# A change to a kernel

A Trainium2 kernel in Tile. Each change is traced through the code before it is run; then its result is given, and at the end why.

## The inputs

From the reference program:

~~~python
kernel_name = 'mk_gnn_resnorm_d2_gnn_128_5eb4c0'
~~~

The reference program's inputs, by name, type and shape:

~~~text
x: float32 [32768, 128]
src: int32 [524288]
dst: int32 [524288]
L0_gnn_eps: float32 []
L0_gnn_W_loc1: float32 [128, 256]
L0_gnn_b_loc1: float32 [256]
L0_gnn_W_loc2: float32 [256, 128]
L0_gnn_b_loc2: float32 [128]
L0_gnn_g1: float32 [128]
L0_gnn_beta1: float32 [128]
L0_gnn_Wq: float32 [128, 128]
L0_gnn_bq: float32 [128]
L0_gnn_Wk: float32 [128, 128]
L0_gnn_bk: float32 [128]
L0_gnn_Wv: float32 [128, 128]
L0_gnn_bv: float32 [128]
L0_gnn_Wo: float32 [128, 128]
L0_gnn_bo: float32 [128]
L0_gnn_g2: float32 [128]
L0_gnn_beta2: float32 [128]
L0_gnn_Wf1: float32 [128, 256]
L0_gnn_bf1: float32 [256]
L0_gnn_Wf2: float32 [256, 128]
L0_gnn_bf2: float32 [128]
L0_gnn_g3: float32 [128]
L0_gnn_beta3: float32 [128]
L1_gnn_Wq: float32 [128, 128]
L1_gnn_bq: float32 [128]
L1_gnn_keys: float32 [512, 128]
L1_gnn_values: float32 [512, 128]
L1_gnn_ln_w: float32 [128]
L1_gnn_ln_b: float32 [128]
~~~

## The kernel

This version passes the check below. Parts that the changes do not touch are left out, as marked.

~~~python
from contextlib import ExitStack
import concourse.bass as bass
import concourse.tile as tile
from concourse import mybir
from concourse.bass import ds
from concourse.masks import make_identity
from concourse._compat import with_exitstack
F32 = mybir.dt.float32
# ... lines 9 to 14 stand in the diff
DVE = mybir.EngineType.DVE
PSUM = bass.MemoryType.PSUM
P = 128
D = 128
BLK = 512
NCH = BLK // P
H = 8
DH = 16
T_STEPS = 3
# ... lines 24 to 29 stand in the diff
GW = 16
# ... lines 31 to 37 stand in the diff
ROW = 3 * D
VECS = (
    "L0_gnn_b_loc2", "L0_gnn_g1", "L0_gnn_beta1", "L0_gnn_bq", "L0_gnn_bk", "L0_gnn_bv",
# ... lines 41 to 44 left out
def sorted_keys(tc, sp, pp, key, spare, ident, iota, done=0):
# ... lines 46 to 49 left out
    bufs = [key, spare]
# ... lines 51 to 69 left out
        hi, lo = s[:, :, 1, :], s[:, :, 0, :]
# ... lines 71 to 78 left out
    def turn(pattern):
        s, d = bufs
        for g in range(CB // 4):
            yield BANK
            ps = pp.tile([P, 4, P], F32, name="turn", tag="m")
            for c in range(4):
                o = (4 * g + c) * P
                nc.tensor.transpose(ps[:, c, :], s[:, o:o + P], ident)
            part = d[:, 4 * g * P:4 * (g + 1) * P].rearrange("p (c q) -> p c q", c=4)
            if pattern is None:
                nc.scalar.copy(part, ps)
            else:
                nc.vector.tensor_tensor(part, ps, pattern[:, None, :].to_broadcast([P, 4, P]), OP.mult)
            yield 512 / 900
        bufs.reverse()
# ... lines 94 to 111 left out
    bufs = [key, spare]
    def stage(j, width, flip=False):
        s, d = (t[:, :width].rearrange("p (a h b) -> p a h b", h=2, b=1 << j) for t in bufs)
        hi, lo = s[:, :, 1, :], s[:, :, 0, :]
# ... lines 116 to 129 left out
    lo, hi = key[:, (1 << m) - (1 << k):1 << m], key[:, 1 << m:][:, ::-1]
# ... lines 131 to 150 left out
        self.ident, self.iota, self.lane_f = ident, iota, lane_f
        self.NW = 2 * P
# ... lines 153 to 156 left out
        self.begin = pool.tile([P, self.NW + 1], F32, name=f"begin_{name}")
        self.at = pool.tile([P, 2], I32, name=f"at_{name}")
# ... lines 159 to 177 left out
            nc.vector.tensor_scalar(part, raw["src"][:, c:c + CH], P - 1, 7, op0=OP.bitwise_and,
                                    op1=OP.logical_shift_left)
# ... lines 180 to 182 left out
            nc.vector.scalar_tensor_tensor(t[:, c:c + CH].bitcast(I32), raw["dst"][:, c:c + CH], P - 1, up,
                                           op0=OP.bitwise_and, op1=OP.bitwise_or)
            yield CH / 1200
        return t
    def sort(self, pool, pp, t, spare, lane, done=0):
# ... lines 188 to 201 left out
        some = pool.tile([P, self.NS], F32, name="some")
# ... lines 203 to 212 left out
        tc, nc, NW, NS, SUB, n = self.tc, self.tc.nc, self.NW, self.NS, self.SUB, self.n
        with tc.tile_pool(name=f"so_w{self.name}", bufs=1) as wp:
# ... lines 215 to 240 left out
            ps = pp.tile([P, P], F32, name="at", tag="m")
# ... lines 242 to 268 left out
                ps = pp.tile([P, P], F32, name="at", tag="m")
# ... lines 270 to 274 left out
        tc, nc, NW, n = self.tc, self.tc.nc, self.NW, self.n
        C = NT // P
        begin = self.begin
        with tc.tile_pool(name=f"so_o{self.name}", bufs=2) as wp, \
# ... lines 279 to 332 left out
                lo = wp.tile([P, 2, P], F32, name="lo")
# ... lines 334 to 350 left out
    nc.vector.tensor_scalar(dst, dst, n, None, op0=OP.logical_shift_left)
# ... lines 352 to 360 left out
class Grid:
    NBAD = 12
    PADL = 1 << 10
    NC2 = 2 * KS + OW + SH
    Q = 2 * P * KS
    OL = OV * P
    LOW = (1 << Order.WSHIFT) - 1
    def __init__(self, tc, main, over, dram, pool):
        self.tc, self.main, self.over = tc, main, over
        NW = 2 * P
# ... lines 371 to 377 stand in the diff
        self.groups = pool.tile([P, P // GW], F32, name="groups")
        self.earlier = pool.tile([P, P], F32, name="earlier")
# ... lines 380 to 391 left out
    def share(self, pp, pool, keys, others, n, bad, slot, shared):
        nc = self.tc.nc
        L = SH * P
# ... lines 395 to 397 left out
        ps = pp.tile([P, 1], F32, name="sh_off", tag="m")
        nc.tensor.matmul(ps, self.earlier, over, start=True, stop=True)
# ... lines 400 to 436 left out
        ps = pp.tile([P, SH, G], F32, name="sh_sum", tag="m")
# ... lines 438 to 443 left out
        ps = pp.tile([P, len(srcs), P], F32, name="turn", tag="m")
# ... lines 445 to 450 left out
        tile, whole = dst
# ... lines 452 to 465 left out
        nc.vector.tensor_tensor_scan(rank, same, same, 0.0, op0=OP.mult, op1=OP.add)
        yield n / 560
    def build(self, pp):
# ... lines 469 to 472 left out
        NW = 2 * P
        LW = self.over.F // 2
        one = WL / 900
        two = WL / 1700
        three = WL / 660 * WAIT
        with tc.tile_pool(name="gr", bufs=1) as sp:
            self.group_consts(sp)
            at = self.NBAD - 4
            ramp = sp.tile([P, WL], F32, name="ramp")
# ... lines 482 to 493 left out
            for h in range(2):
                with tc.tile_pool(name=f"gr_h{h}", bufs=1) as hp:
# ... lines 496 to 572 left out
                    with tc.tile_pool(name=f"gr_c{h}", bufs=1) as ap:
                        slot = ap.tile([P, NC2, P], BF16, name="slot")
# ... lines 575 to 694 left out
                        row = ap.tile([P, 2, KS, P], BF16, name="row")
                        for g in range(2):
                            for r in range(0, KS, 3):
                                yield from self.turned(pp, [va[:, g, r + j, :] for j in range(3)],
                                            slot[:, g * KS + r:g * KS + r + 3, :])
                                yield from self.turned(pp, [vb[:, g, r + j, :] for j in range(3)], row[:, g, r:r + 3, :])
                        nc.sync.dma_start(
                            mine["slot"].rearrange("p (c w) -> p c w", c=NC2)[:, :, h * P:(h + 1) * P], slot)
                        nc.sync.dma_start(
                            mine["row"].rearrange("p (g h f) -> p g h f", g=2, h=2)[:, :, h, :],
                            row.rearrange("p g r w -> p g (r w)"))
                        half = ap.tile([P, KS, 2, P], BF16, name="half")
# ... lines 707 to 713 stand in the diff
    def build_more(self, lane, pp):
        tc, nc, OL = self.tc, self.tc.nc, self.OL
        over = self.over
        with tc.tile_pool(name="mo_s", bufs=1) as sp:
# ... lines 718 to 724 left out
        L = OL + P
        with tc.tile_pool(name="mo", bufs=1) as sp:
            slot = sp.tile([P, OW + SH, 2, P], BF16, name="slot")
# ... lines 728 to 731 left out
            for h in range(2):
                words.append(sp.tile([P, L], I32, name=f"word{h}"))
# ... lines 734 to 780 left out
        with tc.tile_pool(name="gr_b", bufs=1) as sp, tc.tile_pool(name="gr_bp", bufs=1, space=PSUM) as pp:
# ... lines 782 to 789 left out
def tile_gnn_resnorm(ctx: ExitStack, tc: tile.TileContext, a: dict, out: bass.AP):
# ... lines 791 to 793 left out
    NB = N // BLK
    NW = N // P
# ... lines 796 to 799 left out
    def dram(name, shape, dt=F32):
        return nc.dram_tensor(name, shape, dt, kind="Internal").ap()
# ... lines 802 to 809 left out
    def one(ap):
        return ap.rearrange("p o d -> p (o d)")
    cp = ctx.enter_context(tc.tile_pool(name="consts", bufs=1))
    ident = cp.tile([P, P], F32, name="ident")
# ... lines 814 to 835 left out
    b1 = [half[:, k:k + 1] for k in range(2)]
# ... lines 837 to 903 left out
        ps = pp.tile([P, NCH, P], F32, name="tr")
# ... lines 905 to 909 left out
        nc.vector.tensor_reduce(nm, s, AX.X, OP.max, negate=True)
        pr = wp.tile([P, BLK], F32, name="pr", bufs=AHEAD + 2)
        nc.scalar.activation(pr, s, AF.Exp, bias=nm, accum_out=sums)
        return pr
    def transposed(pp, pr, pt):
        ps = pp.tile([P, NCH, P], F32, name="tr")
# ... lines 916 to 918 left out
    def layer_norm_steps(wp, y, o, scale=None, shift=None):
# ... lines 920 to 938 left out
    def layer_norm(wp, y, o, scale=None, shift=None):
# ... lines 940 to 952 left out
    def mlp(wp, pp, hT, w1, bias1, w2, extra=None):
# ... lines 954 to 958 left out
        ps = pp.tile([P, BLK], F32, name="mm")
# ... lines 960 to 963 left out
        tiles = [pool.tile([P, width], F32, name=f"rows{k}") for k in range(8)]
# ... lines 965 to 969 left out
        with tc.tile_pool(name="deg", bufs=1) as wp:
            some = wp.tile([P, NW], F32, name="some")
# ... lines 972 to 980 left out
        with tc.tile_pool(name="any_s", bufs=1) as sp, tc.tile_pool(name="any_t", bufs=2, space=PSUM) as pp:
# ... lines 982 to 997 left out
        with tc.tile_pool(name="l0", bufs=1) as bp:
# ... lines 999 to 1003 left out
                    tc.tile_pool(name="l0_seg", bufs=4, space=PSUM) as p_g:
                g_tiles = gather_tiles(gp, D + 1)
                for i in blocks(2):
                    for step in segment_tiles(i, "dst", a["x"], agg, wp, g_tiles, p_g, D + 1):
# ... lines 1008 to 1023 left out
                    uT = wp.tile([P, BLK], F32, name="uT")
                    nc.vector.scalar_tensor_tensor(uT, ps, v["L0_gnn_b_loc2"], xT, op0=OP.add, op1=OP.add)
# ... lines 1026 to 1064 left out
    def layer1_any():
        order_any("src")
        with tc.tile_pool(name="l1", bufs=1) as bp:
            agg = bp.tile([P, NW, D], F32, name="agg1")
            for step_t in range(T_STEPS):
# ... lines 1070 to 1080 left out
                        steps = segment_tiles(i, "src", nx_d[step_t], agg, wp, g_tiles, p_g, D)
                        t = {}
                        def project():
                            ps = transpose_block(p_tr, xb, "x")
                            xT = wp.tile([P, BLK], F32, name="xT")
                            nc.scalar.copy(xT, ps)
                            ps = p_s.tile([P, BLK], F32, name="s")
                            nc.tensor.matmul(ps, w["WqT"], xT, start=True, stop=True)
                            t["q"] = wp.tile([P, BLK], F32, name="qT")
                            nc.scalar.activation(t["q"], ps, AF.Identity, bias=v["L1_gnn_bq"])
                            t["part"] = wp.tile([P, NCH, D], F32, name="part")
# ... lines 1092 to 1094 left out
                            sums = wp.tile([P, 1], F32, name="sums", bufs=4)
# ... lines 1096 to 1105 left out
                            nc.vector.scalar_tensor_tensor(t["part"][:, c, :], xb[:, c, :], 0.4, ret,
                                                           op0=OP.mult, op1=OP.add)
# ... lines 1108 to 1110 left out
                with tc.tile_pool(name=f"up_w{step_t}", bufs=2) as wp:
                    for i in blocks(UNROLL):
                        part = wp.tile([P, NCH, D], F32, name="part")
# ... lines 1114 to 1136 left out
    SL = 2 * KS * P
    slots_d = [[dram(f"slots{t}{h}", (P, NW, KS * ROW), BF16) for h in range(2)] for t in range(2)]
    rows_d = [dram(f"rows{t}", (N, ROW + 2 * (t == T_STEPS)), BF16) for t in range(T_STEPS + 1)]
    pick_d = dram("pick", (NW, P, SL), FP8)
    gc = {}
    def grid_consts(pool):
        gc["iota1"] = pool.tile([P, P], BF16, name="iota1")
        nc.vector.tensor_scalar(gc["iota1"], iota, 1.0, None, op0=OP.add)
        gc["lane1"] = pool.tile([P, 1], F32, name="lane1")
        nc.vector.tensor_scalar(gc["lane1"], lane_f, 1.0, None, op0=OP.add)
        gc["down"] = pool.tile([P, P], BF16, name="down")
        nc.vector.tensor_copy(gc["down"], gc["lane1"].to_broadcast([P, P]))
        gc["ident"] = pool.tile([P, P], BF16, name="ident_b")
        nc.vector.tensor_copy(gc["ident"], ident)
# ... lines 1151 to 1156 left out
    def ramp_in_psum(pool):
        t = pool.tile([P, P], BF16, name="ramp_p")
        nc.tensor.transpose(t, gc["down"], gc["ident"])
        return t
    class Exchange:
# ... lines 1162 to 1167 stand in the diff
        def load_tables(self, pool):
            self.slot = pool.tile([P, NW, NC2, 2], BF16, name="slot")
            with tc.tile_pool(name="slot_l", bufs=1) as lp:
                t = lp.tile([P, NC2, NW], BF16, name="slot_1")
                nc.sync.dma_start(t.rearrange("p c w -> p (c w)"), self.grid["slot"])
# ... lines 1173 to 1178 left out
        def split_steps(self, wp, b, x, rest):
# ... lines 1180 to 1183 left out
            def end():
                nc.vector.tensor_sub(r[:, :, 2, :], rest, r[:, :, 1, :])
                nc.sync.dma_start(kept_of(self.table, b), flat(t))
# ... lines 1187 to 1189 left out
        def split(self, wp, b, x, rest):
            t, steps = self.split_steps(wp, b, x, rest)
# ... lines 1192 to 1194 left out
        def known_pick(self, wp, w):
            pick = wp.tile([P, SL], FP8, name="pick", bufs=3)
            nc.sync.dma_start(pick, pick_d[w])
            return pick
        def pick(self, wp, pp, tag, w):
            pick = wp.tile([P, SL], FP8, name="pick", bufs=3)
            for j in range(SL // BLK):
                nc.vector.tensor_scalar(pick[:, j * BLK:(j + 1) * BLK], self.listed_row(pp, tag, w, j), gc["lane1"],
                                        None, op0=OP.is_equal, saturate=False)
            return pick
        def listed_row(self, pp, tag, w, j):
            ps = pp.tile([P, BLK], F32, name="row_p", tag=tag)
# ... lines 1207 to 1223 stand in the diff
                o = (2 * m + j) * P
                nc.tensor.matmul(ps[:, j, :ROW], pick[:, o:o + P], r, start=True, stop=True)
            if m == 0:
                st["y"] = wp.tile([P, 2, KS, ROW], BF16, name="y_o")
            y = st["y"]
            dst = y.rearrange("p h r d -> p (h r) d")[:, 2 * m:2 * m + 2, :]
            (nc.vector.tensor_copy if to_dve else nc.scalar.copy)(dst, ps[:, :, :ROW])
# ... lines 1231 to 1233 left out
        def fetch(self, wp, i, bufs):
            y = wp.tile([P, 2, KS, ROW], BF16, name="y_i", bufs=bufs)
            nc.sync.dma_start(y.rearrange("p h r d -> p h (r d)"),
                              self.slots[i // P][i % P].rearrange("(h p) f -> p h f", p=P))
            def listed(n, index, name, bufs):
                g = wp.tile([P, n, self.width], BF16, name=name, bufs=bufs)
                for k in range(n):
                    nc.gpsimd.indirect_dma_start(out=g[:, k, :], out_offset=None, in_=self.table,
                                                 in_offset=bass.IndirectOffsetOnAxis(ap=index[:, k:k + 1], axis=0))
                return g
            g = listed(OW, self.other[:, i, :], "listed", bufs)
            if i % GW == 0:
                self.common = listed(SH, self.shared[:, i // GW, :], "common", 2)
            return y, g, self.common
# ... lines 1248 to 1263 left out
    class Sums:
        def __init__(self, ex, wp, p_g, ramp, lead, early=1):
# ... lines 1266 to 1277 left out
        def steps(self, i, close, extra=()):
            st = {}
            def begin():
                self.ask(i + self.lead)
                st["ps"] = self.p_g.tile([P, ROW + 1], F32, name="seg")
            def end():
                del self.got[i], self.oh[i]
                close(st["ps"])
            adds = [lambda k=k: self.ex.add(st["ps"], self.oh[i], self.got[i], k) for k in range(NC2)]
            out = [begin, adds[0], lambda: self.hot(i + self.early)]
            extra = list(extra)
            for k in range(1, NC2):
                out.append(adds[k])
# ... lines 1291 to 1297 stand in the diff
        qb = gp.tile([P, 2], F32, name="qb")
        kb = gp.tile([P, 2], F32, name="kb")
        at = gp.tile([P, 1], I32, name="at_i")
        for o in range(2):
            nc.vector.tensor_scalar(qs[:, o:o + 1], par[o], DH ** -0.5, None, op0=OP.mult)
            nc.vector.tensor_mul(qb[:, o:o + 1], qs[:, o:o + 1], v["L0_gnn_bq"])
            nc.vector.tensor_scalar(at, lane, 31, None, op0=OP.bitwise_and)
            nc.vector.tensor_scalar(kb[:, o:o + 1], at, float(xr[o]), None, op0=OP.is_equal)
# ... lines 1306 to 1316 left out
        vx = [gp.tile([P, NCH, H // 2, 4, DH], F32, name=f"vx{i}") for i in range(2)]
        for t in vx:
            nc.vector.memset(t[:, :, :, 1:3, :], 1.0)
        st = {}
        def pair():
            return pp.tile([P, 2, BLK], F32, name="s", tag="s")
        def one_bank():
# ... lines 1324 to 1336 stand in the diff
            for c in range(NCH):
                nc.tensor.transpose(ps[:, c * P:(c + 1) * P], xb[:, c, :], ident)
            t["xT"] = wp.tile([P, BLK], F32, name="xaT", bufs=3)
            nc.scalar.copy(t["xT"], ps)
        def project(b, n):
            t = st[b]
            ps = one_bank()
            nc.tensor.matmul(ps, w[{"q": "Wq", "k": "Wk"}[n]], t["xT"], start=True, stop=True)
            for o in range(2):
                t[n, o] = wp.tile([P, BLK], F32, name=f"{n}{o}")
                if n == "q":
                    nc.scalar.activation(t[n, o], ps, AF.Identity, bias=qb[:, o:o + 1], scale=qs[:, o:o + 1])
                else:
                    nc.scalar.activation(t[n, o], ps, AF.Identity, bias=kb[:, o:o + 1], scale=par[o])
        def project_v(b):
            t = st[b]
            t["ps"] = ps = one_bank()
            for c in range(NCH):
                nc.tensor.matmul(ps[:, c * P:(c + 1) * P], t["xT"][:, c * P:(c + 1) * P], w["Wv"],
                                 start=True, stop=True)
        def place_v(b):
            t = st[b]
            t["v"] = vx[b % 2]
            for o in range(2):
                nc.vector.tensor_tensor(
                    t["v"][:, :, :, 3 * o, :],
                    t["ps"].rearrange("p (c s o e) -> p c s o e", c=NCH, o=2, e=DH)[:, :, :, o, :],
                    bv.rearrange("p (s o e) -> p s o e", o=2, e=DH)[:, None, :, o, :]
                    .to_broadcast([P, NCH, H // 2, DH]), OP.add)
        def scores(b, o, c, i):
            t = st[b]
            t["two", i] = ps = pair()
            for s in (2 * i, 2 * i + 1):
                nc.tensor.matmul(ps[:, s % 2, :], t["q", o][32 * s:32 * s + 32, c * P:(c + 1) * P],
                                 t["k", o][32 * s:32 * s + 32, :], start=True, stop=True)
        def maxima(b, o, c, i):
            m = mx[o].rearrange("p c (s z) -> p c s z", z=32)
            nc.vector.tensor_reduce(m[:, c, 2 * i:2 * i + 2, xr[o]], st[b].pop(("two", i)), AX.X, OP.max, negate=True)
        def lower(b, o):
            st[b]["ps"] = ps = one_bank()
            for c in range(NCH):
# ... lines 1378 to 1384 stand in the diff
            ps = pair()
            for s in (2 * i, 2 * i + 1):
# ... lines 1387 to 1393 stand in the diff
            if c == 0:
                t["o"] = p_pv.tile([P, BLK], F32, name="pv")
            for s in range(4):
                nc.tensor.matmul(t["o"][32 * s:32 * s + 32, :],
                                 t["v"][:, c, s, 2 * o:2 * o + 2, :].rearrange("p z e -> p (z e)"),
# ... lines 1399 to 1411 stand in the diff
            t = st[b]
            t["ps"] = one_bank()
            for c in range(NCH):
                nc.tensor.matmul(t["ps"][:, c * H // 2:(c + 1) * H // 2], t["sum"][:, c * P:(c + 1) * P], pick1[o],
                                 start=True, stop=True)
        def inverse(b, o):
            t = st[b]
            if o == 0:
                t["rec"] = wp.tile([P, NCH, H // 2, 2], F32, name="arec")
            nc.vector.reciprocal(t["rec"][:, :, :, o],
                                 t["ps"][:, :NCH * H // 2].rearrange("p (c s) -> p c s", c=NCH))
            if o == 1:
                t["wide"] = wp.tile([P, NCH * H, DH], F32, name="awide", bufs=1)
                nc.scalar.copy(t["wide"], t["rec"].rearrange("p c s o -> p (c s o)").unsqueeze(2)
                               .to_broadcast([P, NCH * H, DH]))
        def swapped(b):
            t = st[b]
            t["ps"] = one_bank()
            for c in range(NCH):
                nc.tensor.matmul(t["ps"][:, c * P:(c + 1) * P],
                                 t["wide"][:, c * H:(c + 1) * H, :].rearrange("p h e -> p (h e)"), ident,
                                 start=True, stop=True)
        def scaled(b):
            t = st[b]
            nc.vector.tensor_tensor(t["val"], t["val"], t["ps"], OP.mult)
        def out_of(b):
            t = st[b]
            t["ps"] = one_bank()
            nc.tensor.matmul(t["ps"], w["Wo"], t["val"], start=True, stop=True)
        def finish(b):
            t = st.pop(b)
            wT = wp.tile([P, BLK], F32, name="aT", bufs=1)
            nc.vector.scalar_tensor_tensor(wT, t["ps"], v["L0_gnn_bo"], t["xT"], op0=OP.add, op1=OP.add)
# ... lines 1445 to 1457 stand in the diff
                    first.append(lambda: attend(b, o, k // 2 - 1))
# ... lines 1459 to 1465 stand in the diff
                if k == 1 and nxt:
                    first.append(lambda: project(b + 1, "q"))
                if k == 3 and nxt:
                    first.append(lambda: project(b + 1, "k"))
                if k == 5 and nxt:
                    first.append(lambda: project_v(b + 1))
                    then.append(lambda: place_v(b + 1))
                if k == 7 and pre:
                    first.append(lambda: summed(b - 1, 1))
                    then.append(lambda: inverse(b - 1, 1))
            else:
                if k == 1 and pre:
                    first.append(lambda: swapped(b - 1))
                    then.append(lambda: scaled(b - 1))
                if k == 3 and pre:
                    first.append(lambda: out_of(b - 1))
                    then.append(lambda: finish(b - 1))
# ... lines 1483 to 1489 stand in the diff
            b, o = begin_of(p)
            for k in range(8):
                yield lambda k=k: weights(b, o, *divmod(k, 2))
                at = ahead(p, k)
                if at:
                    yield lambda at=at: scores(*at)
                first, then = between(p, k)
                yield from first
                if at:
# ... lines 1499 to 1516 stand in the diff
        def tile(self, shape, dt, name, tag):
            return self.pool.tile(shape, dt, name=name, tag=self.tag)
    def spread_x():
        ex = Exchange("dst", slots_d[1], rows_d[T_STEPS])
        with tc.tile_pool(name="l0r", bufs=1) as gp, tc.tile_pool(name="l0e", bufs=2) as wp, \
                tc.tile_pool(name="l0e_p", bufs=2, space=PSUM) as p_k, \
                tc.tile_pool(name="l0e_e", bufs=3, space=PSUM) as p_e:
            grid_consts(gp)
            ex.load_rows(gp)
            xb, rows, ends, picks, bands, y = {}, {}, {}, {}, {}, {}
# ... lines 1527 to 1535 left out
            def row_of(w):
                if w < NW:
                    bands[w] = wp.tile([P, SL], BF16, name="band")
# ... lines 1539 to 1544 left out
                        nc.vector.tensor_scalar(picks[w], bands.pop(w), gc["lane1"], None, op0=OP.is_equal)
                elif w < NW:
                    if j == 0:
                        picks[w] = wp.tile([P, SL], FP8, name="pick")
                    nc.vector.tensor_scalar(picks[w][:, j * BLK:(j + 1) * BLK], ex.listed_row(p_k, "row_p", w, j),
                                            gc["lane1"], None, op0=OP.is_equal, saturate=False)
# ... lines 1551 to 1560 left out
            with tc.manual_schedule():
# ... lines 1562 to 1569 left out
                for w in range(NW):
# ... lines 1571 to 1576 left out
                    for m in range(KS):
                        ex.spread(wp, p_e, "exp", w, picks[w], rows[b][:, c, :], m, y, m == 2 or (m == 5 and w % 2))
                        if m % 2:
                            pick(w + 1, m // 2)
# ... lines 1581 to 1583 left out
                for _ in more["steps"] or ():
                    pass
    def layer0_grid():
# ... lines 1587 to 1634 stand in the diff
                load(0)
                for b in range(NB + 1):
                    rest = local(b - 1, prev) if b else []
                    if b == NB:
# ... lines 1639 to 1642 left out
                    st = {"x": xs.pop(b), "h": wp.tile([P, NCH, D], F32, name="hn")}
                    def close(ps, c, b=b, st=st):
# ... lines 1645 to 1648 left out
                        nc.scalar.copy(degs[:, b * NCH + c:b * NCH + c + 1], ps[:, ROW:])
                    steps = []
# ... lines 1651 to 1664 stand in the diff
        c12 = cp.tile([P, 1], F32, name="c12g")
        nc.vector.tensor_add(c12, c1, c2)
        with tc.tile_pool(name="ff_w", bufs=3) as wp, tc.tile_pool(name="ff_mm", bufs=6, space=PSUM) as p_mm:
            for b in range(NB):
                wT = wp.tile([P, BLK], F32, name="wT")
                nc.sync.dma_start(wT, attn_d[b])
                uT = wp.tile([P, BLK], F32, name="uT")
                nc.sync.dma_start(uT, u_d[b])
# ... lines 1673 to 1682 left out
    def layer1_grid(v_d, s3, c3):
        exs = [Exchange("src", slots_d[t % 2], rows_d[t]) for t in range(T_STEPS)]
        with tc.tile_pool(name="l1g", bufs=1) as gp:
# ... lines 1686 to 1701 left out
                def turn():
                    ps = p_tr.tile([P, NCH, P], F32, name="tr")
                    for c in range(NCH):
                        nc.tensor.transpose(ps[:, c, :], st["v"][:, c * P:(c + 1) * P], ident)
                    nc.vector.tensor_add(st["x0"], st["x0"], ps)
# ... lines 1707 to 1734 left out
                def project():
                    ps = p_tr.tile([P, NCH, P], F32, name="tr")
                    for c in range(NCH):
                        nc.tensor.transpose(ps[:, c, :], st["x"][:, c, :], ident)
                    st["xT"] = wp.tile([P, BLK], F32, name="xT")
                    nc.scalar.copy(st["xT"], ps.rearrange("p c n -> p (c n)"))
# ... lines 1741 to 1751 left out
                def scores(c):
                    if c == 0:
                        st["pt"] = wp.tile([P, NCH, BLK], F32, name="pt")
                        st["sums"] = wp.tile([P, NCH], F32, name="sums")
                    s = p_s.tile([P, BLK], F32, name="s")
                    nc.tensor.matmul(s, st["q"][:, c * P:(c + 1) * P], keysT, start=True, stop=True)
                    st["pr", c] = softmax_rows(wp, s, st["sums"][:, c:c + 1])
                def turn(c):
                    ps = p_tr.tile([P, NCH, P], F32, name="tr")
                    for k in range(NCH):
                        nc.tensor.transpose(ps[:, k, :], st["pr", c][:, k * P:(k + 1) * P], ident)
                    nc.scalar.copy(st["pt"][:, :, c * P:(c + 1) * P], ps)
# ... lines 1764 to 1808 left out
                def begin():
                    ask_part(t, b + 1, wp)
                    st["part"], *st["x1"] = parts.pop(b)
                    st["x"] = wp.tile([P, NCH, D], F32, name="xn", bufs=5)
# ... lines 1813 to 1823 left out
            def finish(b, st, wp):
                def prepare():
                    st["x2"] = wp.tile([P, NCH, D], F32, name="x2")
                    st["o"] = wp.tile([P, NCH, D], F32, name="o")
                    st["a"] = layer_norm_steps(wp, st["x"], st["x2"], ln_w, ln_b)
                    st["b"] = layer_norm_steps(wp, st["x2"], st["o"])
                    st["a"][0]()
                def sum_up():
                    st["a"][1]()
                    nc.vector.tensor_add(st["x2"], st["x2"], st["x1"][0])
                def end():
                    st["b"][1]()
                    nc.scalar.dma_start(rows_of(out, b), st["o"])
                return [prepare, sum_up, lambda: st["b"][0](), end]
# ... lines 1838 to 1864 left out
            with tc.tile_pool(name="l1w", bufs=2) as wp, \
# ... lines 1866 to 1868 left out
                    tc.tile_pool(name="l1_tr", bufs=1, space=PSUM) as p_tr:
# ... lines 1870 to 1889 left out
            with tc.tile_pool(name="l1z", bufs=2) as wp, \
                    tc.tile_pool(name="l1z_r", bufs=1, space=PSUM) as p_r, \
                    tc.tile_pool(name="l1z_seg", bufs=4, space=PSUM) as p_g:
# ... lines 1893 to 1905 left out
    grid = Grid(tc, by_dst, by_src, dram, cp)
    flag = cp.tile([1, 1], I32, name="flag")
    def prologue(pp):
        with tc.tile_pool(name="so_k", bufs=1) as kp:
# ... lines 1910 to 1916 left out
        yield from grid.build(pp)
    with tc.tile_pool(name="atg", bufs=1) as gp, tc.tile_pool(name="ata", bufs=2) as ap, \
            tc.tile_pool(name="at_s", bufs=3, space=PSUM) as p_s, \
            tc.tile_pool(name="at_pv", bufs=1, space=PSUM) as p_pv, \
# ... lines 1921 to 1927 stand in the diff
                quota += SHARE
                while edges is not None and quota > 0 and (f or us != BANK):
# ... lines 1930 to 1932 left out
                    elif us < 0:
                        quota = (2 * us + 1) * SHARE
# ... lines 1935 to 1937 left out
                pass
    spread_x()
# ... lines 1940 to 1945 stand in the diff
        with tc.tile_pool(name="gc", bufs=1) as pool:
            grid_consts(pool)
            degs = pool.tile([P, NW], F32, name="degs")
# ... lines 1949 to 1975 left out
~~~

## The check

Each version is built for the chip and then run in the instruction-level simulator with its race detector on. The run must end, and the outputs must be finite and agree with the reference within bounds. A version can fail by a data race, a semaphore race, a deadlock, NaN or inf, wrong values, a read of memory that it has not written, or a refusal by the build. The simulator fills memory that was never written with NaN and refuses most reads of bytes that still belong to an earlier tile. Tile gives a tile its slot at its first write; tiles of one tag take their slots in the order in which the code first writes them, while other ready work may be reordered; a deadlock over slots is found when the kernel is built. The race detector takes semaphore waits and drains, with what follows from them, as order. Queue order serves between TensorE's matmuls and transposes, except in the row-tile case below; on another engine it does not order a compute instruction's write after an earlier compute instruction's read, whatever the distance. It also counts as data races, when nothing orders them, two engines on one PSUM bank and 32-partition quadrant, reads included; two matmuls from different row tiles of one tiling mode into one bank and quadrant; and two Pool instructions in which different Q7 cores both read or both write the same 16 partitions, the cores being counted from each operand's start partition. A wait on an engine's compute instruction covers its earlier compute instructions. Most reads of SBUF or PSUM bytes last written under another tensor's name are refused, padding included.

## Change 1, to the kernel above

~~~diff
--- before.py
+++ after.py
@@ -9,6 +9,7 @@
 I32 = mybir.dt.int32
 BF16 = mybir.dt.bfloat16
 FP8 = mybir.dt.float8e4
+U8 = mybir.dt.uint8
 AF = mybir.ActivationFunctionType
 OP = mybir.AluOpType
 AX = mybir.AxisListType
@@ -24,6 +25,7 @@
 EPS = 1e-5
 AHEAD = 2
 UNROLL = 4
+BESIDE = 52
 KS = 6
 OV = 6
 OW = 5
@@ -31,7 +33,7 @@
 SH = 2
 WL = 2304
 BIN = 1024
-SHARE = 1.3
+SHARE = 1.75
 MORE = 0.28
 WAIT = -1
 BANK = 0
@@ -371,7 +373,8 @@
         self.out = {k: {"slot": dram(f"slot_{k}", (P, NW * self.NC2), BF16),
                         "other": dram(f"other_{k}", (P, NW * OW), I32),
                         "shared": dram(f"shared_{k}", (P, NW // GW * SH), I32),
-                        "row": dram(f"row_{k}", (P, 2 * 2 * KS * P), BF16)} for k in ("src", "dst")}
+                        "row": dram(f"row_{k}", (P, 2 * 2 * KS * P), U8 if k == "src" else BF16)}
+                    for k in ("src", "dst")}
         self.more = dram("more", (P, 2, self.over.F // 2), I32)
         self.bad = pool.tile([P, self.NBAD], F32, name="bad")
         tc.nc.vector.memset(self.bad, 0.0)
@@ -707,7 +710,7 @@
                         nc.scalar.copy(half.rearrange("p r g w -> p g r w"), vb)
                         nc.sync.dma_start(theirs["slot"][:, h * KS * NW:(h + 1) * KS * NW],
                                           half.rearrange("p r g w -> p (r g w)"))
-                        row2 = ap.tile([P, 2, KS, P], BF16, name="row2")
+                        row2 = ap.tile([P, 2, KS, P], U8, name="row2")
                         nc.scalar.copy(row2, va)
                         nc.sync.dma_start(theirs["row"][:, h * Q:(h + 1) * Q],
                                           row2.rearrange("p g r w -> p (g r w)"))
@@ -1162,6 +1165,7 @@
         def __init__(self, key, slots, table):
             self.grid, self.slots, self.table = grid.out[key], slots, table
             self.width = table.shape[1]
+            self.bands = {}
         def load_rows(self, pool):
             self.row = pool.tile([P, 2, SL], BF16, name="row")
             nc.sync.dma_start(self.row.rearrange("p h f -> p (h f)"), self.grid["row"])
@@ -1207,17 +1211,19 @@
             nc.tensor.matmul(ps, gc["ident"][:, w % P:w % P + 1].to_broadcast([P, P]),
                              self.row[:, w // P, j * BLK:(j + 1) * BLK], start=True, stop=True)
             return ps
-        def keep_pick(self, wp, pp, tag, w, counts):
-            st = {}
-            def part(j):
-                if j == 0:
-                    st["pick"] = wp.tile([P, SL], FP8, name="pick", bufs=3)
-                nc.vector.tensor_scalar(st["pick"][:, j * BLK:(j + 1) * BLK], self.listed_row(pp, tag, w, j),
-                                        gc["lane1"], None, op0=OP.is_equal, op1=OP.add,
-                                        accum_out=counts[:, j:j + 1], saturate=False)
-                if j == SL // BLK - 1:
-                    nc.sync.dma_start(pick_d[w], st["pick"])
-            return [lambda j=j: part(j) for j in range(SL // BLK)]
+        def load_band(self, wp, w):
+            if w < NW:
+                self.bands[w] = wp.tile([P, SL], U8, name="band", bufs=3)
+                src = self.grid["row"][w % P:w % P + 1, w // P * SL:(w // P + 1) * SL]
+                nc.scalar.dma_start(self.bands[w], src.to_broadcast([P, SL]))
+        def keep_pick(self, wp, w, count):
+            def one():
+                self.load_band(wp, w + 2)
+                pick = wp.tile([P, SL], FP8, name="pick", bufs=2)
+                nc.vector.tensor_scalar(pick, self.bands.pop(w), gc["lane1"], None, op0=OP.is_equal, op1=OP.add,
+                                        accum_out=count, saturate=False)
+                nc.sync.dma_start(pick_d[w], pick)
+            return [one]
         def spread(self, wp, pp, tag, w, pick, r, m, st, to_dve):
             ps = pp.tile([P, 2, BLK], F32, name="exp", tag=tag)
             for j in range(2):
@@ -1291,7 +1297,7 @@
                 if k % 4 == 3 and extra:
                     out.append(extra.pop(0))
             return out + extra + [end]
-    def attention_steps(gp, wp, pp, p_pv, p_m):
+    def attention_steps(gp, wp, pp, p_pv, p_m, one, end, lean=False):
         par = [even, odd]
         xr = [DH, 0]
         qs = gp.tile([P, 2], F32, name="qs")
@@ -1324,13 +1330,13 @@
             return p_m.tile([P, BLK], F32, name="m", tag="m")
         xa = {}
         def fetch(b):
-            if b < NB:
+            if b < end:
                 xa[b] = wp.tile([P, NCH, D], F32, name="xa")
                 nc.scalar.dma_start(xa[b], rows_of(a["x"], b))
         def begin(b):
             st[b] = t = {}
-            if b == 0:
-                fetch(0)
+            if b == one:
+                fetch(one)
             fetch(b + 1)
             xb = xa.pop(b)
             ps = one_bank()
@@ -1378,7 +1384,7 @@
                 nc.tensor.transpose(ps[:, c * P:(c + 1) * P], mx[o][:, c, :], ident)
         def lowered(b, o):
             t = st[b]
-            t["ql", o] = wp.tile([P, BLK], F32, name=f"ql{o}")
+            t["ql", o] = wp.tile([P, BLK], F32, name=f"ql{o}", bufs=1)
             nc.vector.tensor_tensor(t["ql", o], t["ps"], t["q", o], OP.add)
         def weights(b, o, c, i):
             t = st[b]
@@ -1387,7 +1393,7 @@
                 nc.tensor.matmul(ps[:, s % 2, :], t["k", o][32 * s:32 * s + 32, c * P:(c + 1) * P],
                                  t["ql", o][32 * s:32 * s + 32, :], start=True, stop=True)
             if i == 0:
-                t["p", c] = wp.tile([P, 4, BLK], F32, name="pT")
+                t["p", c] = wp.tile([P, 4, BLK], F32, name="pT", bufs=1 if lean else 2)
             nc.scalar.activation(t["p", c][:, 2 * i:2 * i + 2, :], ps, AF.Exp)
         def attend(b, o, c):
             t = st[b]
@@ -1399,13 +1405,13 @@
                                  t["p", c][:, s, :], start=(c == 0), stop=(c == NCH - 1))
         def half(b):
             t = st[b]
-            t["sum"] = wp.tile([P, BLK], F32, name="asum")
+            t["sum"] = wp.tile([P, BLK], F32, name="asum", bufs=1)
             nc.scalar.copy(t["sum"], t["o"])
             t["val"] = wp.tile([P, BLK], F32, name="aval")
             nc.scalar.activation(t["val"], t["o"], AF.Identity, scale=even)
         def whole(b):
             t = st[b]
-            t["sum"] = wp.tile([P, BLK], F32, name="asum")
+            t["sum"] = wp.tile([P, BLK], F32, name="asum", bufs=1)
             nc.scalar.copy(t["sum"], t["o"])
             nc.vector.scalar_tensor_tensor(t["val"], t["o"], odd, t["val"], op0=OP.mult, op1=OP.add)
         def summed(b, o):
@@ -1445,13 +1451,13 @@
             nc.vector.bn_stats(stats_w[:, b, :], wT)
             nc.sync.dma_start(attn_d[b], wT)
         def begin_of(p):
-            return divmod(p, 2)
+            return one + p // 2, p % 2
         def ahead(p, k):
             j = 8 * (p + 1) + k + 2
-            return (*begin_of(j // 8), j % 8 // 2, 1 - j % 2) if j < 16 * NB else None
+            return (*begin_of(j // 8), j % 8 // 2, 1 - j % 2) if j < 16 * (end - one) else None
         def between(p, k):
             b, o = begin_of(p)
-            pre, nxt = b > 0, b + 1 < NB
+            pre, nxt = b > one, b + 1 < end
             first, then = [], []
             if k % 2 == 0:
                 if k:
@@ -1459,7 +1465,7 @@
                 elif p:
                     first.append(lambda: attend(*begin_of(p - 1), NCH - 1))
                     then.append(lambda: (whole if o == 0 else half)(begin_of(p - 1)[0]))
-            if k == 6 and p + 1 < 2 * NB:
+            if k == 6 and p + 1 < 2 * (end - one):
                 first.append(lambda: lower(*begin_of(p + 1)))
                 then.append(lambda: lowered(*begin_of(p + 1)))
             if o == 0:
@@ -1483,7 +1489,7 @@
                 if k == 5:
                     first.append(lambda: summed(b, 0))
                     then.append(lambda: inverse(b, 0))
-                if k == 7 and b + 2 < NB:
+                if k == 7 and b + 2 < end:
                     first.append(lambda: begin(b + 2))
             return first, then
         def phase(p):
@@ -1499,18 +1505,18 @@
                     yield lambda at=at: maxima(*at)
                 yield from then
                 yield k in (0, 2, 4)
-        steps = [lambda: begin(0), lambda: project(0, "q"), lambda: project(0, "k"), lambda: project_v(0),
-                 lambda: place_v(0), lambda: begin(1)]
+        steps = [lambda: begin(one), lambda: project(one, "q"), False, lambda: project(one, "k"), False,
+                 lambda: project_v(one), lambda: place_v(one), False, lambda: begin(one + 1), False]
         for p, k in [(0, k) for k in range(8)] + [(1, 0), (1, 1)]:
             at = (*begin_of(p), k // 2, 1 - k % 2)
-            steps += [lambda at=at: scores(*at), lambda at=at: maxima(*at)]
-        steps += [lambda: lower(0, 0), lambda: lowered(0, 0)]
-        for p in range(2 * NB):
+            steps += [lambda at=at: scores(*at), lambda at=at: maxima(*at), False]
+        steps += [lambda: lower(one, 0), lambda: lowered(one, 0), False]
+        for p in range(2 * (end - one)):
             steps += list(phase(p))
-        last = NB - 1
-        steps += [lambda: attend(last, 1, NCH - 1), lambda: whole(last), lambda: summed(last, 1),
-                  lambda: inverse(last, 1)]
-        return steps + [lambda f=f: f(last) for f in (swapped, scaled, out_of, finish)]
+        last = end - 1
+        steps += [lambda: attend(last, 1, NCH - 1), lambda: whole(last), False, lambda: summed(last, 1),
+                  lambda: inverse(last, 1), False, lambda: swapped(last), lambda: scaled(last), False]
+        return steps + [lambda: out_of(last), lambda: finish(last)]
     class Bank:
         def __init__(self, pool, tag):
             self.pool, self.tag = pool, tag
@@ -1587,48 +1593,57 @@
         ex = Exchange("dst", slots_d[1], rows_d[T_STEPS])
         u_d = dram("u_d", (NB, P, BLK))
         v_d = dram("v_d", (NB, P, BLK))
-        with tc.tile_pool(name="l0t", bufs=1) as tp, tc.tile_pool(name="l0c", bufs=2) as wp, \
-                tc.tile_pool(name="l0_s", bufs=1, space=PSUM) as p_s, \
-                tc.tile_pool(name="l0_r", bufs=1, space=PSUM) as p_r, \
-                tc.tile_pool(name="l0_k", bufs=3, space=PSUM) as p_k, \
-                tc.tile_pool(name="l0_seg", bufs=2, space=PSUM) as p_g:
+        nxt = Exchange("src", slots_d[0], rows_d[0])
+        with ExitStack() as pools:
+            tp = pools.enter_context(tc.tile_pool(name="l0t", bufs=1))
             ex.load_tables(tp)
-            nxt = Exchange("src", slots_d[0], rows_d[0])
-            nxt.load_rows(tp)
-            cnt = tp.tile([P, NW, 3], F32, name="cnt")
-            ramp = ramp_in_psum(p_r)
-            sums = Sums(ex, wp, p_g, ramp, 6, 2)
+            cnt = tp.tile([P, NW], F32, name="cnt")
+            wp = pools.enter_context(tc.tile_pool(name="l0c", bufs=2))
+            ap = pools.enter_context(tc.tile_pool(name="l0a", bufs=2))
+            p_s = pools.enter_context(tc.tile_pool(name="l0_s", bufs=2, space=PSUM))
+            p_pv = pools.enter_context(tc.tile_pool(name="l0_pv", bufs=1, space=PSUM))
+            p_m = pools.enter_context(tc.tile_pool(name="l0_m", bufs=1, space=PSUM))
+            p_g = pools.enter_context(tc.tile_pool(name="l0_seg", bufs=2, space=PSUM))
+            turns = [[]]
+            for f in attention_steps(tp, ap, p_s, p_pv, p_m, BESIDE, NB, lean=True):
+                if isinstance(f, bool):
+                    turns.append([])
+                else:
+                    turns[-1].append(f)
+            sums = Sums(ex, wp, p_g, gc["iota1"], 2, 1)
+            def attention(i):
+                lo, hi = (len(turns) * t // NW for t in (i, i + 1))
+                return [lambda: [f() for t in turns[lo:hi] for f in t]]
             def local(b, st):
-                def turn():
-                    ps = p_s.tile([P, 2, BLK], F32, name="s", tag="s")
-                    for i, n in enumerate(("h", "x")):
-                        for c in range(NCH):
-                            nc.tensor.transpose(ps[:, i, c * P:(c + 1) * P], st[n][:, c, :], ident)
-                    st["T"] = wp.tile([P, 2, BLK], F32, name="hxT", bufs=1)
-                    nc.scalar.copy(st["T"], ps)
+                def bank():
+                    return p_m.tile([P, BLK], F32, name="m", tag="m")
+                def turn(i):
+                    if i == 0:
+                        st["T"] = wp.tile([P, 2, BLK], F32, name="hxT", bufs=1)
+                    ps = bank()
+                    for c in range(NCH):
+                        nc.tensor.transpose(ps[:, c * P:(c + 1) * P], st["hx"[i]][:, c, :], ident)
+                    nc.scalar.copy(st["T"][:, i, :], ps)
                 def inner(i):
                     if i == 0:
-                        st["ps"] = p_s.tile([P, 2, BLK], F32, name="s", tag="s")
                         st["act"] = wp.tile([P, 2, BLK], F32, name="act", bufs=1)
-                    nc.tensor.matmul(st["ps"][:, i, :], w["W_loc1"][:, i * D:(i + 1) * D], st["T"][:, 0, :],
-                                     start=True, stop=True)
-                    nc.scalar.activation(st["act"][:, i, :], st["ps"][:, i, :], AF.Relu, bias=b1[i])
-                def outer(i):
-                    if i == 0:
-                        st["ps"] = p_s.tile([P, 2, BLK], F32, name="s", tag="s")
-                    nc.tensor.matmul(st["ps"][:, 0, :], w["W_loc2"][:, i, :], st["act"][:, i, :], start=(i == 0),
-                                     stop=(i == 1))
-                def end():
+                    ps = bank()
+                    nc.tensor.matmul(ps, w["W_loc1"][:, i * D:(i + 1) * D], st["T"][:, 0, :], start=True, stop=True)
+                    nc.scalar.activation(st["act"][:, i, :], ps, AF.Relu, bias=b1[i])
+                def outer():
+                    ps = bank()
+                    for i in range(2):
+                        nc.tensor.matmul(ps, w["W_loc2"][:, i, :], st["act"][:, i, :], start=(i == 0), stop=(i == 1))
                     uT = wp.tile([P, BLK], F32, name="uT")
-                    nc.vector.scalar_tensor_tensor(uT, st["ps"][:, 0, :], v["L0_gnn_b_loc2"], st["T"][:, 1, :],
+                    nc.vector.scalar_tensor_tensor(uT, ps, v["L0_gnn_b_loc2"], st["T"][:, 1, :],
                                                    op0=OP.add, op1=OP.add)
                     nc.vector.bn_stats(stats_u[:, b, :], uT)
                     nc.scalar.dma_start(u_d[b], uT)
-                return [turn, lambda: inner(0), lambda: inner(1), lambda: outer(0), lambda: outer(1), end]
+                return [lambda: turn(0), lambda: turn(1), lambda: inner(0), lambda: inner(1), outer]
             xs = {}
             def load(b):
                 if b < NB:
-                    xs[b] = wp.tile([P, NCH, D], F32, name="xc", bufs=4)
+                    xs[b] = wp.tile([P, NCH, D], F32, name="xc", bufs=3)
                     nc.scalar.dma_start(xs[b], rows_of(a["x"], b))
             def blocks_in_turn():
                 prev = None
@@ -1651,14 +1666,14 @@
                     for c in range(NCH):
                         i = b * NCH + c
                         steps += sums.steps(i, lambda ps, f=close, c=c: f(ps, c),
-                                            nxt.keep_pick(wp, p_k, "row_p", i, cnt[:, i, :]))
+                                            attention(i) + nxt.keep_pick(wp, i, cnt[:, i:i + 1]))
                     weave(rest, steps)
                     prev = st
             with tc.manual_schedule():
+                for i in range(2):
+                    nxt.load_band(wp, i)
                 blocks_in_turn()
-            part = tp.tile([P, NW], F32, name="cnt_s")
-            nc.vector.tensor_reduce(part, cnt, AX.X, OP.add)
-            nc.vector.tensor_add(degs, degs, part)
+            nc.vector.tensor_add(degs, degs, cnt)
             scales(degs)
         s1, c1 = bn_coefs(stats_u, v["L0_gnn_g1"], v["L0_gnn_beta1"], "1g")
         s2, c2 = bn_coefs(stats_w, v["L0_gnn_g2"], v["L0_gnn_beta2"], "2g")
@@ -1921,7 +1936,7 @@
             tc.tile_pool(name="at_m", bufs=1, space=PSUM) as p_m:
         edges, quota, us = prologue(p_m), 0.0, None
         with tc.manual_schedule():
-            for f in attention_steps(gp, ap, p_s, p_pv, p_m):
+            for f in attention_steps(gp, ap, p_s, p_pv, p_m, 0, BESIDE):
                 if not isinstance(f, bool):
                     f()
                     continue
@@ -1940,6 +1955,14 @@
     grid.verdict(flag)
     fits = nc.values_load(flag[0:1, 0:1], min_val=0, max_val=1)
     with tc.If(fits > 0) as branch:
+        with tc.tile_pool(name="arg", bufs=1) as gp, tc.tile_pool(name="ara", bufs=2) as ap, \
+                tc.tile_pool(name="ar_s", bufs=3, space=PSUM) as p_s, \
+                tc.tile_pool(name="ar_pv", bufs=1, space=PSUM) as p_pv, \
+                tc.tile_pool(name="ar_m", bufs=1, space=PSUM) as p_m:
+            with tc.manual_schedule():
+                for f in attention_steps(gp, ap, p_s, p_pv, p_m, BESIDE, NB):
+                    if not isinstance(f, bool):
+                        f()
         layer0_any()
         layer1_any()
     with branch.Else():
~~~

### Trace

1. Hunks in order.
 - Adds `U8` and `BESIDE = 52`; SHARE goes from 1.3 to 1.75.
 - DRAM `row_src` becomes U8, and so does its staging tile `row2`.
 - `Exchange` gets `bands`, `load_band` (tag `band`, 3 slots) and a one-piece `keep_pick` (tag `pick`, 2 slots).
 - `attention_steps` takes `one, end, lean`. `ql{o}` and `asum` get one slot, and `pT` gets one if lean. Booleans are added to the prelude and the tail.
 - `layer0_grid` now has the PSUM pools `l0_s` 2, `l0_pv` 1, `l0_m` 1, `l0_seg` 2. It runs attention blocks 52 to NB-1. `local` moves to tag `m`; the ramp becomes `gc["iota1"]`; the lead drops from 6 to 2 and early from 2 to 1; `cnt` becomes [P, NW].
 - The main attention covers blocks 0 to 51. The `If` branch runs the rest in its own pools.

2. U8 row. The copy is `nc.scalar.copy(row2, va)`, and the values are later compared with `lane1`, which is 1 to 128. Real entries fit a byte. The code for an empty entry is set in omitted lines; 0 would fit the `+ 1` convention. The DMA goes from a U8 tile to `theirs["row"]`, and only "src" is U8. `mine["row"]` stays BF16 and `spread_x` loads "dst" rows as BF16. The pairing holds if `theirs` is src, which `Exchange("dst").load_rows` implies. `nxt.load_rows` is removed, so no printed DMA turns U8 into BF16 on a hardware queue, which the Trainium skill's DMA page reserves for GpSimd.

3. Band addressing. The row width is 2*2*6*128 = 3072 and SL = 1536. For w=0 the source is row 0, columns 0:1536; for w=130 it is row 2, columns 1536:3072. The old select was `ident[:, w % P]` on `row[:, w // P, ...]`, which reads the same bytes. Broadcasting a source is allowed, and each destination element is named once.

4. Band slots. Bands 0 and 1 are loaded first. Trip 0 loads 2 and pops 0. Trip 1 loads 3 into the slot of 0, released by trip 0's `tensor_scalar`. A middle trip w loads w+2 into w-1's slot, which was read earlier on VectorE. `if w < NW` stops the load on the last two trips. The ACT queue waits only for earlier VectorE work, so no cycle arises.

5. `keep_pick`. Input is U8 in SBUF, scalar is fp32 [P,1], output is FP8, and the accumulator is `cnt[:, i:i + 1]` in F32. The op pair is unchanged. One piece of 1536 replaces three, so the sum over three parts is no longer needed and `tensor_add(degs, degs, cnt)` has matching shapes. Every column is written, since i runs over `b * NCH + c`. The two `pick` slots alternate behind the sync stores.

6. Ramp. `ramp_in_psum` transposed `down` (lane + 1), which gives 1 to 128 along the free axis. `iota1` is iota + 1 in BF16, exact to 128, with the same shape. It is written in `grid_consts`, which the Else branch calls, and it stays in an open pool. It no longer holds a PSUM bank.

7. PSUM total in layer0. `pair()` is [P,2,512] F32, 4 KiB, two banks: 2*2 = 4. With pv 1, m 1 and seg 2 (385*4 = 1540 bytes, one bank each) this is 8 of 8. The If branch has 3*2+1+1 = 8. Both fit.

8. Does the single `m` bank get held across a woven step? `attention(i)` runs whole turns in one lambda. Inside a turn, `first` takes at most one bank, and it is read there or in `then`: `swapped`/`scaled` at k=1, `out_of`/`finish` at k=3, `project_v`/`place_v` at k=5, `lower`/`lowered` at k=6, `summed`/`inverse` at 5 or 7, while `project` and `begin` read theirs themselves. The prelude's new `False` marks fall after the two `project` calls, `place_v`, `begin(one + 1)`, `maxima` and `lowered`, never between a writer and its reader; the tail splits after `whole`, `inverse` and `scaled`. `local` takes and reads its bank inside one step. The suspicion closes.

9. `pT` with one slot. Turn k=2 runs `weights(b, o, 1, 0)` first, whose Exp is the first write of p[1]. `attend(b, o, 0)`, which reads p[0], comes later in `yield from first`. Is this a slot deadlock? The Exp on ACT waits for p[0]'s release, which needs attend's matmuls on TensorE. TensorE has weights, then scores, then attend. None of these reads p[1]. `scores` needs the second pair slot: while w(k) holds one slot, s(k) takes the other, which is freed by the Exp or the maxima of k-1, both of which come earlier and need nothing behind s(k). So attend can run while ACT waits, and the Exp follows.

10. The same at a phase edge. At k=0 the Exp for the new p[0] waits for `attend(..., NCH - 1)` of the former phase. That attend adds into an already held pv bank and reads a finished p[3]. `half` or `whole` follows the Exp on ACT or VectorE and frees pv before the next `attend` with c == 0 at k=2. In k=2 the Exp waits for attend(0), which waits for pv, which waits for `half` of k=0, earlier on ACT. No cycle. A builder holding the manual order totally across engines would find this wait unsatisfiable; the printed lines do not show that, and the stated slot rule lets other ready work proceed.

11. `ql` and `asum` with one slot. `lowered` at k=6 of phase p writes the tag of the other parity, last read by the weights of phase p-1. `asum` is written at k=0 and read at k=5 or k=7 of the same phase, before the next write. Both are in program order.

12. Ranges. Grid fixes 2*128 = 256 windows, so NB = 64 if NW agrees. Blocks 52 to 63 form 24 phases. `begin_of(0)` gives (52, 0), and `ahead` stops at j = 192, which is (64, 0). `begin(b+2)` and `fetch` are bounded by `end`. `attention(i)` takes len*t//NW, ending at len, so all turns run. `stats_w` and `attn_d` thus get 0..51 outside and 52..63 in each branch, before `bn_coefs` reads them.

13. SBUF. Added in layer0: ap holds xa 4096, xaT 6144, q/k 16384, ql 4096, pT 8192, asum 2048, aval 4096, rec 256, wide 2048, aT 2048, in all 49408. vx (8192) and two mx of presumably 2048 bring it to about 61.7 KB, plus bands 4608. Saved: rows 6144, cnt 2048, `cnt_s` 1024, pick 1536, xc 2048, and, if buffers follow the lead, four pairs of y (9216) and listed (3860), 52304, and a one-hot 4864. The sums are near level at about 66 KB against 70 KB. The base total cannot be formed.

14. Row tiles. Two `weights` matmuls of one pair go to separate banks (`s % 2`). Reuse of a pair slot by rows 64 and 96 follows the Exp or maxima that freed it, a semaphore wait. `attend` uses all 128 rows with column tiles. No bank conflict appears.

15. Main loop. New `False` marks let the prologue run during the prelude, but `(f or us != BANK)` keeps bank steps out of those points, and no attention bank is held there anyway.

16. Weighing. No certain fault was found. The riskiest new access is the Exp into the single `pT` slot, closed by `attend` being next on TensorE after `scores` with its own free pair slot. Unseen space and the builder's manual ordering remain the doubts. The forecast is a pass.

Verdict before the run: it passes the check (chance of passing: 71 in 100).

### Result

The version passed the check.

## Why change 1 passed

A near version deadlocked:

~~~text
DeadlockException: Deadlock detected!
Tile listed_40676 (needed by I-40679, InstDMACopy from kernel.py::1247) is waiting for a slot of tag 'listed' (without tag= or offset=, a tile's tag is its name) of pool 'l0c' (bufs=3); all of that tag's slots are held by listed_40467, listed_40539, listed_40605.
Tile s_40633 (needed by I-40634, InstMatmult from kernel.py::1376) is waiting for a slot of tag 's' (without tag= or offset=, a tile's tag is its name) of pool 'l0_s' (bufs=2); all of that tag's slots are held by s_40590, s_40628.
[cut]
~~~

From that version to this one:

~~~diff
--- before.py
+++ after.py
@@ -1616,30 +1616,29 @@
                 return [lambda: [f() for t in turns[lo:hi] for f in t]]
             def local(b, st):
-                def turn():
-                    ps = p_s.tile([P, 2, BLK], F32, name="s", tag="s")
-                    for i, n in enumerate(("h", "x")):
-                        for c in range(NCH):
-                            nc.tensor.transpose(ps[:, i, c * P:(c + 1) * P], st[n][:, c, :], ident)
-                    st["T"] = wp.tile([P, 2, BLK], F32, name="hxT", bufs=1)
-                    nc.scalar.copy(st["T"], ps)
+                def bank():
+                    return p_m.tile([P, BLK], F32, name="m", tag="m")
+                def turn(i):
+                    if i == 0:
+                        st["T"] = wp.tile([P, 2, BLK], F32, name="hxT", bufs=1)
+                    ps = bank()
+                    for c in range(NCH):
+                        nc.tensor.transpose(ps[:, c * P:(c + 1) * P], st["hx"[i]][:, c, :], ident)
+                    nc.scalar.copy(st["T"][:, i, :], ps)
                 def inner(i):
                     if i == 0:
-                        st["ps"] = p_s.tile([P, 2, BLK], F32, name="s", tag="s")
                         st["act"] = wp.tile([P, 2, BLK], F32, name="act", bufs=1)
-                    nc.tensor.matmul(st["ps"][:, i, :], w["W_loc1"][:, i * D:(i + 1) * D], st["T"][:, 0, :],
-                                     start=True, stop=True)
-                    nc.scalar.activation(st["act"][:, i, :], st["ps"][:, i, :], AF.Relu, bias=b1[i])
-                def outer(i):
-                    if i == 0:
-                        st["ps"] = p_s.tile([P, 2, BLK], F32, name="s", tag="s")
-                    nc.tensor.matmul(st["ps"][:, 0, :], w["W_loc2"][:, i, :], st["act"][:, i, :], start=(i == 0),
-                                     stop=(i == 1))
-                def end():
+                    ps = bank()
+                    nc.tensor.matmul(ps, w["W_loc1"][:, i * D:(i + 1) * D], st["T"][:, 0, :], start=True, stop=True)
+                    nc.scalar.activation(st["act"][:, i, :], ps, AF.Relu, bias=b1[i])
+                def outer():
+                    ps = bank()
+                    for i in range(2):
+                        nc.tensor.matmul(ps, w["W_loc2"][:, i, :], st["act"][:, i, :], start=(i == 0), stop=(i == 1))
                     uT = wp.tile([P, BLK], F32, name="uT")
-                    nc.vector.scalar_tensor_tensor(uT, st["ps"][:, 0, :], v["L0_gnn_b_loc2"], st["T"][:, 1, :],
+                    nc.vector.scalar_tensor_tensor(uT, ps, v["L0_gnn_b_loc2"], st["T"][:, 1, :],
                                                    op0=OP.add, op1=OP.add)
                     nc.vector.bn_stats(stats_u[:, b, :], uT)
                     nc.scalar.dma_start(u_d[b], uT)
-                return [turn, lambda: inner(0), lambda: inner(1), lambda: outer(0), lambda: outer(1), end]
+                return [lambda: turn(0), lambda: turn(1), lambda: inner(0), lambda: inner(1), outer]
             xs = {}
             def load(b):
~~~

The fragile place is the two-slot tag `s` of pool `l0_s`, which attention's `weights` and `scores` now share. At each even k, `weights` writes a pair and creates a new single-slot `pT`. From the second `pT` on, its Exp must wait for an `attend`, which the code issues on TensorE after `scores`. So `scores` needs the other pair slot free.

The new `local` leaves it free: `bank()` takes tag `m` of `p_m`, and each step reads its bank before ending.

The near version kept `st["ps"]` on tag `s` from `outer(0)` through `outer(1)` to `end`, and a woven attention turn ran between `outer(0)` and `outer(1)`. Its message shows s_40633, for the matmul in `scores`, waiting with both slots held. s_40590 is likely the tile of `local`. s_40628 is likely the `weights` pair: two matmuls, a `pT` tile and an Exp fill the ids up to s_40633. The Exp waits for `attend`, `attend` stands behind `scores`, and `scores` waits for a slot. The blocked `listed` DMA is likely a consequence.

The rule comes from the message and the code: a tag's slot returns only after its last reader, and under `tc.manual_schedule()` TensorE work written behind a blocked matmul cannot free it.

On a chip. No chip run of this version is shown, and a pass in the simulator leaves that open.

The trace in hindsight. Step 8 decided it with "`local` takes and reads its bank inside one step", and step 9 named the other half: `scores` must find its own pair slot while the Exp waits for `attend`. The near version breaks exactly that, and the passing version does not have the fault.

The recount agrees: 8 banks, 24 phases, 192 as the bound of j, 49408 bytes for the attention pool and 69968 saved under the assumed buffer counts.

Step 2 (code for an empty entry), step 13 (base total, one-hot size) and step 15 rested partly on left-out lines. The message's `bufs=3` for `listed` agrees with step 13's guess that buffers follow the lead. The pass settles the space doubt and step 10's doubt over manual order.

To carry over. When work that allocates from a small PSUM tag is woven between steps of another routine, check that no tile of that tag stays live across the seam, and count the slots needed while a single-slot SBUF tile makes the reader of one of them wait.
